# A change to a kernel

A Trainium2 kernel in raw Bass. Each change is traced through the code before it is run; then its result is given, and at the end why.

## The inputs

The reference program's inputs, by name, type and shape:

~~~text
x: float32 [625, 768]
src: int32 [10625]
dst: int32 [10625]
edge_type_3: int32 [10625]
edge_type_34: int32 [10625]
node_type_3: int32 [625]
L0_gnn_W_rel: float32 [34, 768, 768]
L0_gnn_W_root: float32 [768, 768]
L0_gnn_b_rgcn: float32 [768]
L0_gnn_W_gcn: float32 [768, 768]
L0_gnn_b_gcn: float32 [768]
L1_gnn_W1: float32 [768, 768]
L1_gnn_b1: float32 [768]
L1_gnn_W2: float32 [768, 768]
L1_gnn_b2: float32 [768]
L2_gnn_node_emb: float32 [3, 128]
L2_gnn_w_rel1: float32 [3, 896, 896]
L2_gnn_w_root1: float32 [896, 896]
L2_gnn_b1: float32 [896]
L2_gnn_w_rel2: float32 [3, 896, 768]
L2_gnn_w_root2: float32 [896, 768]
L2_gnn_b2: float32 [768]
L2_gnn_w_rel3: float32 [3, 768, 768]
L2_gnn_w_root3: float32 [768, 768]
L2_gnn_b3: float32 [768]
L3_gnn_W: float32 [768, 768]
L3_gnn_b: float32 [768]
~~~

## The kernel

This version passes the check below. Parts that the changes do not touch are left out, as marked.

~~~python
from contextlib import ExitStack
import concourse.bass as bass
from concourse import mybir
ALU = mybir.AluOpType
ACT = mybir.ActivationFunctionType
AX_X = mybir.AxisListType.X
F32 = mybir.dt.float32
F32R = mybir.dt.float32r
F16 = mybir.dt.float16
I32 = mybir.dt.int32
U16 = mybir.dt.uint16
N = 625
NT = 5
NP = N // NT
NPC = NP + 1
NC = NT * NPC
PART = (3 * NPC, 2 * NPC)
BANK = 512
LEFT = BANK - PART[0]
E = 10625
# ... lines 21 to 31 stand in the diff
        nc.clear_and_free_semaphores(made)
        nc.all_engine_barrier()
    ctx.callback(clear)
    def sem(name):
# ... lines 36 to 46 stand in the diff
        sem = semaphores(nc, tag, ctx)
        raw = sb("raw", [EP, 3, EC], I32)
        val = sb("val", [EP, 3, EC], F32)
        node_tile = sb("node_tile", [EP, 2, EC], F32)
        key = sb("key", [EP, EC], F32)
# ... lines 52 to 56 left out
        zeros = sb("zeros", [EP, 1], F32)
        part_cnt = sb("part_cnt", [EP, keys], F16)
        before = sb("before", [EP, keys], F32)
        lower = sb("lower", [EP, EP], F16)
        ones = sb("ones", [EP, 128], F16)
        total_i = sb("total_i", [EP, keys], I32)
        tiles_f = sb("tiles_f", [EP, keys], F32)
        tiles_end = sb("tiles_end", [EP, keys], F32)
        base = sb("base", [EP, keys], F32)
# ... lines 66 to 70 left out
        slot_iota = sb("slot_iota", [EP, SLOT, chunk], F16)
        tile_iota = sb("tile_iota", [EP, slots], F16)
        slot_of = sb("slot_of", [EP, EC], F16)
        loads = sb("loads", [EP, 2, EC], F16)
        is_slot = sb("is_slot", [EP, 2, SLOT, chunk], F16)
# ... lines 76 to 81 stand in the diff
        consts_ready = sem("consts_ready")
        counted = sem("counted")
        summed = sem("summed")
        chunk_ready = sem("chunk_ready")
        chunk_used = sem("chunk_used")
        step = sem("step")
        done = sem("done")
        block = ctx.enter_context(nc.Block())
        @block.sync
# ... lines 91 to 96 stand in the diff
                           allow_small_or_imprecise_dtypes=True).then_inc(consts_ready, 1)
            nc.gpsimd.iota(tile_iota[:], [[1, slots]], base=0, channel_multiplier=0,
                           allow_small_or_imprecise_dtypes=True).then_inc(consts_ready, 1)
            nc.gpsimd.memset(ones[:], 1.0).then_inc(consts_ready, 1)
            nc.gpsimd.memset(zeros[:], 0.0).then_inc(consts_ready, 1)
            nc.gpsimd.memset(lower[:], 1.0).then_inc(consts_ready, 1)
            pool.wait_ge(consts_ready, 5)
            nc.gpsimd.affine_select(out=lower[:], in_=lower[:], compare_op=ALU.is_gt, fill=0.0, base=0,
# ... lines 105 to 110 stand in the diff
            def then(ins):
                chain[0] += 1
                ins.then_inc(step, 1)
                dve.wait_ge(step, chain[0])
# ... lines 115 to 130 left out
            dve.wait_ge(consts_ready, 6)
# ... lines 132 to 135 left out
                                      zeros[:].broadcast_to([EP, keys * EC]), 0.0, ALU.add, ALU.add))
            ends = running[:, :, EC - 1]
            then(v.tensor_copy(part_cnt[:, 0:1], ends[:, 0:1]))
            v.tensor_tensor(part_cnt[:, 1:keys], ends[:, 1:keys], ends[:, 0:keys - 1], ALU.subtract).then_inc(counted, 1)
# ... lines 140 to 150 stand in the diff
                then(v.tensor_scalar(counts[0:1, 0, 0:keys], base[0:1, :], 1.0 / lot, None, ALU.mult))
                then(v.tensor_scalar(counts[0:1, 1, 0:keys], tiles_f[0:1, :], 1.0 / lot, None, ALU.mult))
            then(v.scalar_tensor_tensor(before[:], base[:], float(SLOT), ps_cnt[:, 0, 0:keys], ALU.mult, ALU.add))
            then(v.tensor_scalar(before[:], before[:], 1.0, None, ALU.subtract))
# ... lines 155 to 168 left out
            for n in range(EC // chunk):
# ... lines 170 to 174 left out
                if n == 0:
                    dve.wait_ge(consts_ready, 7)
# ... lines 177 to 182 left out
                last.then_inc(chunk_ready, 1)
# ... lines 184 to 187 left out
        def _(pe):
            pe.wait_ge(consts_ready, 6)
            pe.wait_ge(counted, 1)
            nc.tensor.matmul(ps_cnt[:, 0, 0:keys], lower[:], part_cnt[:], start=True, stop=True)
            nc.tensor.matmul(ps_cnt[:, 1, 0:keys], ones[:, 0:EP], part_cnt[:], start=True, stop=True).then_inc(summed, 1)
            for n in range(EC // chunk):
                pe.wait_ge(chunk_ready, n + 1)
                for c in range(chunk):
                    for i in range(2):
                        last = nc.tensor.matmul(ps_slot[:, i, 0:slots], at_slot[:, n % 2, i, :, c], is_tile[:, n % 2, c, :],
                                                start=(n == 0 and c == 0),
                                                stop=(n == EC // chunk - 1 and c == chunk - 1))
# ... lines 200 to 233 stand in the diff
            return nc.s_assert_within(i, 0, lots - 1, skip_runtime_bounds_check_because="all edges fit slots_of tiles")
        block = ctx.enter_context(nc.Block())
        @block.gpsimd
        def _(pool):
# ... lines 238 to 244 stand in the diff
            def then(ins):
                chain[0] += 1
# ... lines 247 to 253 stand in the diff
                i = lot_number(n)
                dve.wait_ge(onehots_free, i + 1)
                for j in range(lot):
                    at = bass.ds(lot * i + j, 1)
                    v.tensor_scalar(is_src[:, i % ring, j, :], node_iota[:, 0:NP], slot_src[:, at], None, ALU.is_equal)
                    ins = v.tensor_scalar(is_dst[:, i % ring, j, :], node_iota[:], slot_dst[:, at], None, ALU.is_equal)
                ins.then_inc(onehots_ready, 1)
            dve.wait_ge(copied, keys + 2)
            for t in range(1, types):
                before = cnt[:, 0:NT, :] if t == 1 else adj_all[:]
# ... lines 264 to 321 stand in the diff
            sp.dma_start(adj.rearrange("k p c -> p k c"), cnt[:]).then_inc(stored, 16)
            sp.wait_ge(stored, 16)
def newton_rsqrt(v, then, out, d, tmp):
    then(v.tensor_tensor(tmp, out, out, ALU.mult))
    then(v.tensor_tensor(tmp, tmp, d, ALU.mult))
    then(v.tensor_scalar(tmp, tmp, -0.5, 1.5, ALU.mult, ALU.add))
    then(v.tensor_tensor(out, out, tmp, ALU.mult))
def row_statistics(v, stats, x, k):
    half = x.shape[2] // 2
    for i in range(2):
        last = v.bn_stats(stats[:, k, i, :], x[:, k, i * half:(i + 1) * half])
    return last
def normalise(nc, tag, x, h):
    width = x.shape[2]
    with ExitStack() as ctx:
        def sb(name, shape, dt):
            return ctx.enter_context(nc.sbuf_tensor(f"{tag}_{name}", shape, dt))
        sem = semaphores(nc, tag, ctx)
# ... lines 340 to 343 left out
        tmp = sb("tmp", [NP, NT], F32)
        inverted = sem("inverted")
        rooted = sem("rooted")
        step = sem("step")
        block = ctx.enter_context(nc.Block())
        @block.scalar
        def _(act):
            act.wait_ge(inverted, 1)
            nc.scalar.activation(rstd[:], rstd[:], ACT.Sqrt).then_inc(rooted, 1)
        @block.vector
        def _(dve):
            chain = [0]
            def then(ins):
                chain[0] += 1
                ins.then_inc(step, 1)
                dve.wait_ge(step, chain[0])
            v = nc.vector
            for k in range(NT):
                last = row_statistics(v, stats, x, k)
            then(last)
            for k in range(NT):
                last = v.bn_aggr(moments[:, k, :], stats[:, k])
            then(last)
            then(v.tensor_scalar(var[:], moments[:, :, 1], EPS, None, ALU.add))
            v.reciprocal(rstd[:], var[:]).then_inc(inverted, 1)
            dve.wait_ge(rooted, 1)
            newton_rsqrt(v, then, rstd[:], var[:], tmp[:])
            for k in range(NT):
                last = v.tensor_scalar(h[:, k, 0:width], x[:, k, :], moments[:, k, 0:1], rstd[:, k:k + 1],
                                       ALU.subtract, ALU.mult)
            then(last)
            v.tensor_scalar(h[:, :, 0:width], h[:, :, 0:width], 0.0, None, ALU.max)
def load_rows(nc, tag, source, h, parts, types, emb, dinv, adj_all, a):
    width = source.shape[1]
    h_hi, h_lo = parts
    with ExitStack() as ctx:
        def sb(name, shape, dt):
            return ctx.enter_context(nc.sbuf_tensor(f"{tag}_{name}", shape, dt))
        sem = semaphores(nc, tag, ctx)
# ... lines 383 to 392 left out
        block = ctx.enter_context(nc.Block())
        @block.sync
        def _(sp):
            with nc.allow_non_contiguous_dma(reason="five node types per partition"):
                sp.dma_start(type_i[:], types.rearrange("(k p) -> p k", p=NP)).then_inc(types_loaded, 16)
            sp.dma_start(emb_rows[:], emb.unsqueeze(0).broadcast_to([NP, rows, dim])).then_inc(types_loaded, 16)
            for k in range(NT):
                sp.dma_start(h[:, k, 0:width], source[k * NP:(k + 1) * NP, :]).then_inc(loaded[k], 16)
        @block.scalar
        def _(act):
            nc.scalar.preload_act_table(ACT.Sqrt)
            nc.scalar.copy(a[:], adj_all[:])
            act.wait_ge(rows_ready, 1)
            nc.scalar.copy(h_hi[:, :, width:width + dim], h[:, :, width:width + dim]).then_inc(hi_ready, 1)
            for k in range(NT):
                act.wait_ge(rows_ready, k + 2)
                nc.scalar.copy(h_hi[:, k, 0:width], h[:, k, 0:width]).then_inc(hi_ready, 1)
# ... lines 410 to 412 left out
            def then(ins):
                chain[0] += 1
                ins.then_inc(step, 1)
                dve.wait_ge(step, chain[0])
# ... lines 417 to 446 left out
def layer(nc, tag, h, parts, a, width, out_width, bias, w_rel, relations, adj=None, w_root=None, adj_all=None,
# ... lines 448 to 453 left out
    ring = 3
    with ExitStack() as ctx:
        def sb(name, shape, dt):
            return ctx.enter_context(nc.sbuf_tensor(f"{tag}_{name}", shape, dt))
        sem = semaphores(nc, tag, ctx)
        h_hi, h_lo = parts or (None, None)
        a_raw = sb("a_raw", [NP, NT, NC], U16) if mean else None
        ones = sb("ones", [NP, 128], F32R) if mean else None
# ... lines 462 to 474 left out
        tmp = sb("tmp", [NP, NT], F32)
        ps_g = ctx.enter_context(nc.psum_tensor(f"{tag}_ps_g", [128, 2, 2 * BANK], F32))
        ps_o = ctx.enter_context(nc.psum_tensor(f"{tag}_ps_o", [128, 2, 2, BANK], F32))
# ... lines 478 to 494 left out
        inverted = sem("inverted")
        rooted = sem("rooted")
# ... lines 497 to 507 left out
        block = ctx.enter_context(nc.Block())
# ... lines 509 to 538 left out
        def _(pool):
            if mean:
                nc.gpsimd.memset(ones_f[:], 1.0).then_inc(ones_ready, 1)
                pool.wait_ge(ones_ready, 1)
                nc.gpsimd.tensor_copy(ones[:], ones_f[:]).then_inc(ones_ready, 1)
# ... lines 544 to 589 left out
            def then(ins):
                chain[0] += 1
                ins.then_inc(step, 1)
                dve.wait_ge(step, chain[0])
# ... lines 594 to 697 left out
        def _(pe):
            t = nc.tensor
            def products(s):
                for d in range(NT):
# ... lines 702 to 716 left out
                    mm.then_inc(o_summed, 1)
            def over_edges(r, first):
                for f in range(fc):
# ... lines 720 to 731 left out
                    mm.then_inc(g_summed, 1)
            if root:
                for f in range(fc):
                    if f >= 2:
                        pe.wait_ge(g_ready, f - 1)
                    for d in range(NT):
                        at = LEFT + column(d)
                        mm = t.transpose(ps_g[:, f % 2, at:at + NP], h[:, d, f * 128:(f + 1) * 128], ident[0:NP, 0:NP])
                    mm.then_inc(g_summed, 1)
                products(0)
            if mean:
                pe.wait_ge(ones_ready, 2)
                with pe.Fori(0, relations) as r:
                    pe.wait_ge(a_ready, r + 2)
                    pe.wait_ge(g_freed, r * per + 1)
                    for k in range(NT):
                        for p in range(2):
                            at, cols = (LEFT, slice(0, PART[0])) if p == 0 else (BANK, slice(PART[0], NC))
                            mm = t.matmul(ps_g[:, 0, at:at + PART[p]], ones[:], a[:, k, cols],
                                          start=(k == 0), stop=(k == NT - 1))
                    mm.then_inc(g_summed, 1)
                    over_edges(r, 1)
                    products(step_of(r))
# ... lines 755 to 765 stand in the diff
            return ctx.enter_context(nc.sbuf_tensor(f"{tag}_{name}", shape, dt))
        sem = semaphores(nc, tag, ctx)
        node_half = (320, N - 320)
        cols = 3 * UNIT
# ... lines 770 to 781 left out
        cnt = sb("cnt", [u_max, N], F32)
        present = sb("present", [u_max, N], F32)
        zeros = sb("zeros", [u_max, 1], F32)
# ... lines 785 to 792 left out
        rank_hi = sb("rank_hi", [NP, NT, u_max], F32)
        rank_lo = sb("rank_lo", [NP, NT, u_max], F16)
        cnt_hi = sb("cnt_hi", [NP, NT, u_max], F32)
        cnt_lo = sb("cnt_lo", [NP, NT, u_max], F32)
# ... lines 797 to 805 stand in the diff
        empty = sb("empty", [SLOT, u_max, UNIT], F32)
        row_cnt = sb("row_cnt", [SLOT, u_max, UNIT], F32)
# ... lines 808 to 813 stand in the diff
        ps_row = ctx.enter_context(nc.psum_tensor(f"{tag}_ps_row", [SLOT, 2, BANK], F32))
        ps_x = ctx.enter_context(nc.psum_tensor(f"{tag}_ps_x", [128, 2, 256], F32))
        assert u_max <= 2 * per_bank
        loaded = sem("loaded")
        consts_ready = sem("consts_ready")
        nodes_ready = sem("nodes_ready")
        nodes_used = sem("nodes_used")
        counted = sem("counted")
        type_ready = sem("type_ready")
        type_turned = sem("type_turned")
        same_ready = sem("same_ready")
# ... lines 825 to 827 left out
        rows_ready = sem("rows_ready")
        rows_used = sem("rows_used")
        rows_done = sem("rows_done")
# ... lines 831 to 836 stand in the diff
        @block.sync
        def _(sp):
            sp.dma_start(dst_i[:], dst.rearrange("(p c) -> p c", p=EP)).then_inc(loaded, 16)
            sp.wait_ge(lists_copied, 1)
            flat = targets.rearrange("u (t s) -> (u t) s", s=SLOT)
            sp.dma_start(flat[0:128, :], list_rows[:, 0, :]).then_inc(stored, 16)
            sp.dma_start(flat[128:UNIT * u_max, :], list_rows[0:UNIT * u_max - 128, 1, :]).then_inc(stored, 16)
            sp.wait_ge(stored, 32)
        @block.gpsimd
        def _(pool):
            def iota(to, pattern, channel=0, base=0):
                nc.gpsimd.iota(to, pattern, base=base, channel_multiplier=channel,
                               allow_small_or_imprecise_dtypes=True).then_inc(consts_ready, 1)
            iota(node_iota[:], [[1, N]])
            iota(unit_iota[:], [[1, u_max]])
            iota(tile_iota[:], [[1, UNIT]])
# ... lines 853 to 863 stand in the diff
            def then(ins):
                chain[0] += 1
                ins.then_inc(step, 1)
# ... lines 867 to 873 stand in the diff
            then(v.tensor_tensor(is_unit[:], unit_iota[:].unsqueeze(1).broadcast_to([EP, EC, u_max]),
                                 unit[:].unsqueeze(2).broadcast_to([EP, EC, u_max]), ALU.is_equal))
            for c in range(EC):
                if c >= 4:
                    dve.wait_ge(nodes_used, c - 3)
                v.tensor_scalar(is_node[:, c % 4, :], node_iota[:], dst_f[:, c:c + 1], None,
                                ALU.is_equal).then_inc(nodes_ready, 1)
# ... lines 881 to 883 left out
            v.tensor_scalar(type_of[:], type_of[:], float(types - 1), None, ALU.min).then_inc(type_ready, 1)
# ... lines 885 to 889 left out
            v.tensor_scalar(same_type[:], type_of[0:u_max, :], type_col[:], None, ALU.is_equal).then_inc(same_ready, 1)
            dve.wait_ge(counted, 1)
            then(v.tensor_copy(cnt[:, 0:node_half[0]], ps_cnt[:, 0, 0:node_half[0]]))
            v.tensor_copy(cnt[:, node_half[0]:N], ps_cnt[:, 1, 0:node_half[1]]).then_inc(same_ready, 1)
            dve.wait_ge(same_ready, 2)
            then(v.tensor_scalar(present[:], cnt[:], 1.0, None, ALU.min))
            then(v.tensor_tensor_scan(rank[:], present[:], zeros[:].broadcast_to([u_max, N]), 0.0, ALU.add, ALU.add))
            then(v.tensor_scalar(third[:], rank[:, N - 1:N], float(TWO), None, ALU.is_gt))
# ... lines 898 to 903 stand in the diff
            dve.wait_ge(turned, 1)
            then(v.tensor_copy(rank_t[:], ps_t[:, 0, 0:NT * u_max].rearrange("p (k u) -> p k u", k=NT)))
            then(v.tensor_copy(cnt_t[:], ps_t[:, 1, 0:NT * u_max].rearrange("p (k u) -> p k u", k=NT)))
            then(v.tensor_copy(plan[0:1, 1, 0:u_max], ps_x[0:1, 1, 0:u_max]))
# ... lines 908 to 931 stand in the diff
                u0, u1 = bank * per_bank, min(u_max, (bank + 1) * per_bank)
                ps = ps_row[:, bank, 0:(u1 - u0) * cols].rearrange("p (u a t) -> p u a t", a=3, t=UNIT)
                v.tensor_scalar(row_dst[:, u0:u1, :], ps[:, :, 0, :], -1.0, None, ALU.add)
# ... lines 935 to 947 left out
            v.tensor_copy(list_rows[0:UNIT * u_max - 128, 1, :],
                          ps_x[0:UNIT * u_max - 128, 1, 0:SLOT]).then_inc(lists_copied, 1)
        @block.tensor
        def _(pe):
            t = nc.tensor
            for c in range(EC):
# ... lines 954 to 956 left out
                t.matmul(ps_cnt[:, 1, 0:node_half[1]], is_unit[:, c, :], is_node[:, c % 4, node_half[0]:N],
                         start=(c == 0), stop=(c == EC - 1)).then_inc(nodes_used, 1)
            pe.wait_ge(nodes_used, EC)
            t.nop().then_inc(counted, 1)
# ... lines 961 to 966 stand in the diff
            pe.wait_ge(ranked, 1)
            for k in range(NT):
                for i, a in enumerate((rank, type_cnt)):
                    t.transpose(ps_t[:, i, k * u_max:(k + 1) * u_max], a[:, k * NP:(k + 1) * NP], ident[0:u_max, 0:u_max])
            t.transpose(ps_x[0:1, 1, 0:u_max], third[:], ident[0:u_max, 0:u_max]).then_inc(turned, 1)
            for k in range(NT):
# ... lines 973 to 980 stand in the diff
            t.nop().then_inc(rows_done, 1)
            pe.wait_ge(lists_ready, 1)
            flat = row_dst[:].rearrange("p u t -> p (u t)")
            t.transpose(ps_x[:, 0, 0:SLOT], flat[:, 0:128], ident[:])
            t.transpose(ps_x[0:UNIT * u_max - 128, 1, 0:SLOT], flat[:, 128:UNIT * u_max], ident[:]).then_inc(lists_turned, 1)
def add_means(nc, tag, units, w_rel, rows, sums, plan, src_index, slot_dst, row_index, row_inv, targets):
# ... lines 987 to 989 left out
    with ExitStack() as ctx:
        def sb(name, shape, dt):
            return ctx.enter_context(nc.sbuf_tensor(f"{tag}_{name}", shape, dt))
        sem = semaphores(nc, tag, ctx)
# ... lines 994 to 1006 left out
        ps_g = ctx.enter_context(nc.psum_tensor(f"{tag}_ps_g", [128, 2, BANK], F32))
        ps_y = ctx.enter_context(nc.psum_tensor(f"{tag}_ps_y", [SLOT, UNIT, 2, BANK], F32))
# ... lines 1009 to 1045 left out
        block = ctx.enter_context(nc.Block())
        @block.sync
        def _(sp):
            def load(u, first):
                kind = sp.value_load(plan[0:1, 0, bass.ds(u, 1)], min_val=0, max_val=w_rel.shape[0] - 1)
                if not first:
                    sp.wait_ge(picked, u)
                sp.dma_start(list_now[:], targets[bass.ds(u, 1), :].broadcast_to([SLOT, UNIT_COLS])).then_inc(list_loaded, 16)
                for f in range(fc):
                    if not first:
                        sp.wait_ge(w_ready, fc * u - fc + f + 1)
                    sp.dma_start(w_raw[:, f, :], w_rel[bass.ds(kind, 1), f * 128:(f + 1) * 128, :].rearrange("a f o -> f (a o)"))\
                        .then_inc(w_loaded[f], 16)
            load(0, True)
            end = count(sp)
            with sp.Fori(1, end + 1) as u:
                load(nc.s_assert_within(u, 1, units - 1, skip_runtime_bounds_check_because="as above"), False)
            sp.wait_ge(w_loaded[fc - 1], 16 * end + 16)
            sp.sem_inc(waited, 1)
# ... lines 1065 to 1149 left out
        def _(dve):
# ... lines 1151 to 1171 left out
            with dve.Fori(0, count(dve)) as n:
                u = unit(n)
                third = has_third(dve, u)
                def split_g(tiles):
                    per = per_bank(tiles)
                    for f in range(0, fc, per):
                        dve.wait_ge(g_hi_ready, fc * u + f + per)
                        at = slice(0, tiles * SLOT)
                        v.tensor_tensor(g_lo[:, f:f + per, at], sums_in_bank(f // per, tiles),
                                        g_hi[:, f:f + per, at].bitcast(F32), ALU.subtract).then_inc(g_ready, per)
# ... lines 1182 to 1198 left out
        def _(pe):
            t = nc.tensor
            with pe.Fori(0, count(pe)) as n:
                u = unit(n)
                third = has_third(pe, u)
                def sums_and_products(tiles):
# ... lines 1205 to 1208 left out
                    for f in range(fc):
# ... lines 1210 to 1214 left out
                        for j in range(UNIT):
                            for part, e in enumerate((e_hi, e_lo)):
                                mm = t.matmul(sums, e[:, j, f * 128:(f + 1) * 128], pick[:, j, 0:cols],
                                              start=(j == 0 and part == 0), stop=(j == UNIT - 1 and part == 1))
                        if f % per == per - 1:
                            mm.then_inc(g_summed, per)
                    pe.wait_ge(y_ready, 2 * u + 2)
                    for f in range(fc):
                        pe.wait_ge(g_ready, fc * u + f + 3)
                        pe.wait_ge(w_ready, fc * u + f + 1)
                        for j in range(tiles):
                            at = slice(j * SLOT, (j + 1) * SLOT)
                            for g, w in ((g_hi, w_hi), (g_hi, w_lo), (g_lo, w_hi)):
                                for o in range(2):
                                    mm = t.matmul(ps_y[:, j, o, 0:half], g[:, f, at], w[:, f, o * half:(o + 1) * half],
                                                  start=(f == 0 and g is g_hi and w is w_hi),
# ... lines 1231 to 1267 stand in the diff
    rows0 = nc.dram_tensor("rows0", (N, dim), F32, kind="Internal").ap()
    sums0 = nc.dram_tensor("sums0", (N + UNIT_COLS, dim), F32, kind="Internal").ap()
    with ExitStack() as ctx:
        x = ctx.enter_context(nc.sbuf_tensor("x_rows", [NP, NT, dim], F32))
        h = ctx.enter_context(nc.sbuf_tensor("h_rows", [NP, NT, wide], F32))
# ... lines 1273 to 1287 stand in the diff
        with ExitStack() as part:
            def sb(name, shape, dt):
                return part.enter_context(nc.sbuf_tensor(name, shape, dt))
            slot_src = sb("s0_slot_src", [SLOT, UNIT * units], F32)
            slot_dst = sb("s0_slot_dst", [SLOT, UNIT * units], F32)
            src_index = sb("s0_src_index", [SLOT, UNIT * units], I32)
            row_index = sb("s0_row_index", [SLOT, UNIT * units], I32)
            row_inv = sb("s0_row_inv", [SLOT, UNIT * units], F32)
            plan = sb("s0_plan", [1, 4, units], I32)
            with ExitStack() as early:
# ... lines 1298 to 1306 stand in the diff
        a = ctx.enter_context(nc.sbuf_tensor("a", [NP, NT, NC], F32R))
        load_rows(nc, "l0_load", sums0[0:N, :], h, parts, d["node_type_3"], d["L2_gnn_node_emb"], dinv, adj_all, a)
        def gcn(tag, w, b, **how):
            layer(nc, tag, h, parts, a, dim, dim, d[b], d[w], 1, dinv=dinv, **how)
# ... lines 1311 to 1339 left out
~~~

## The check

Each version is built for the chip and then run in the instruction-level simulator with its race detector on. The run must end, and the outputs must be finite and agree with the reference within bounds. A version can fail by a data race, a semaphore race, a deadlock, NaN or inf, wrong values, a read of memory that it has not written, or a refusal by the build. The simulator fills memory that was never written with NaN and refuses most reads of bytes that still belong to an earlier tile. The race detector takes semaphore waits and drains, with what follows from them, as order. Queue order serves between TensorE's matmuls and transposes, except in the row-tile case below; on another engine it does not order a compute instruction's write after an earlier compute instruction's read, whatever the distance. It also counts as data races, when nothing orders them, two engines on one PSUM bank and 32-partition quadrant, reads included; two matmuls from different row tiles of one tiling mode into one bank and quadrant; and two Pool instructions in which different Q7 cores both read or both write the same 16 partitions, the cores being counted from each operand's start partition. A wait on an engine's compute instruction covers its earlier compute instructions. Most reads of SBUF or PSUM bytes last written under another tensor's name are refused, padding included.

## Change 1, to the kernel above

~~~diff
--- before.py
+++ after.py
@@ -21,11 +21,14 @@
 EP = 125
 EC = E // EP
 SLOT = 128
+LOT = 6
+UNIT = 3
+UNIT_COLS = UNIT * SLOT
 EPS = 1e-5
 def column(n_tile):
     return n_tile * NPC
-def slots_of(keys, lot=1):
-    return (E // (lot * SLOT) + keys + (lot > 1)) * lot
+def slots_of(keys, lot):
+    return (E // (lot * SLOT) + keys + 1) * lot
 def semaphores(nc, tag, ctx):
     made = []
     def clear():
@@ -36,11 +39,12 @@
         made.append(nc.alloc_semaphore(f"{tag}_{name}"))
         return made[-1]
     return sem
-def sort_edges(nc, tag, src, dst, etype, keys, lot, slot_src, slot_dst, counts, lots=None, tile_of=None):
+def sort_edges(nc, tag, src, dst, etype, keys, lot, slot_src, slot_dst, counts=None, lots=None, tile_of=None,
+               beside=None):
     slots = slots_of(keys, lot)
     by_tile = tile_of is None
     chunk = 17
-    assert EC % chunk == 0 and slots <= BANK and lot in (1, 3)
+    assert EC % chunk == 0 and slots <= BANK
     with ExitStack() as ctx:
         def sb(name, shape, dt):
             return ctx.enter_context(nc.sbuf_tensor(f"{tag}_{name}", shape, dt))
@@ -76,6 +80,12 @@
         at_slot = sb("at_slot", [EP, 2, 2, SLOT, chunk], F16)
         is_tile = sb("is_tile", [EP, 2, chunk, slots], F16)
         lots_i = sb("lots_i", [EP, keys], I32)
+        if beside is not None:
+            spare = sb("spare", [SLOT, UNIT, beside[3].shape[1]], F32)
+            x_loaded = sem("x_loaded")
+            spare_ready = sem("spare_ready")
+            spare_stored = sem("spare_stored")
+            ident_cleared = sem("ident_cleared")
         ps_cnt = ctx.enter_context(nc.psum_tensor(f"{tag}_ps_cnt", [EP, 2, BANK], F32))
         ps_slot = ctx.enter_context(nc.psum_tensor(f"{tag}_ps_slot", [SLOT, 2, BANK], F32))
         loaded = sem("loaded")
@@ -91,6 +101,13 @@
         def _(sp):
             for i, a in enumerate((src, dst, etype)):
                 sp.dma_start(raw[:, i, :], a.rearrange("(p c) -> p c", p=EP)).then_inc(loaded, 16)
+            if beside is not None:
+                x_dram, x, _, spare_rows = beside
+                sp.dma_start(x[:], x_dram.rearrange("(k p) f -> p k f", p=NP)).then_inc(x_loaded, 16)
+                sp.wait_ge(spare_ready, 1)
+                sp.dma_start(spare_rows.rearrange("(t p) f -> p t f", p=SLOT), spare[:]).then_inc(spare_stored, 16)
+                sp.wait_ge(x_loaded, 16)
+                sp.wait_ge(spare_stored, 16)
         @block.gpsimd
         def _(pool):
             nc.gpsimd.iota(key_iota[:], [[1, keys]], base=0, channel_multiplier=0,
@@ -105,6 +122,13 @@
                                     pattern=[[1, EP]], channel_multiplier=-1).then_inc(consts_ready, 1)
             nc.gpsimd.iota(slot_iota[:], [[1, SLOT], [0, chunk]], base=0, channel_multiplier=0,
                            allow_small_or_imprecise_dtypes=True).then_inc(consts_ready, 1)
+            if beside is not None:
+                ident = beside[2]
+                nc.gpsimd.memset(spare[:], 0.0).then_inc(spare_ready, 1)
+                nc.gpsimd.memset(ident[:], 0.0).then_inc(ident_cleared, 1)
+                pool.wait_ge(ident_cleared, 1)
+                nc.gpsimd.affine_select(out=ident[:], in_=ident[:], compare_op=ALU.not_equal, fill=1.0, base=0,
+                                        pattern=[[-1, 128]], channel_multiplier=1)
         @block.vector
         def _(dve):
             chain = [0]
@@ -140,11 +164,8 @@
             dve.wait_ge(summed, 1)
             then(v.tensor_scalar(total_i[:], ps_cnt[:, 1, 0:keys], float(SLOT - 1), None, ALU.add))
             then(v.tensor_scalar(total_i[:], total_i[:], 7, None, ALU.logical_shift_right))
-            if lot == 1:
-                then(v.tensor_scalar(tiles_f[:], total_i[:], 1.0, None, ALU.max))
-            else:
-                then(v.tensor_scalar(lots_i[:], total_i[:], 1.0 / lot, 1.0 / lot, ALU.mult, ALU.add))
-                then(v.tensor_scalar(tiles_f[:], lots_i[:], 1.0, float(lot), ALU.max, ALU.mult))
+            then(v.tensor_scalar(lots_i[:], total_i[:], 1.0 / lot, (lot - 1) / (2 * lot), ALU.mult, ALU.add))
+            then(v.tensor_scalar(tiles_f[:], lots_i[:], 1.0, float(lot), ALU.max, ALU.mult))
             then(v.tensor_tensor_scan(tiles_end[:], tiles_f[:], zeros[:].broadcast_to([EP, keys]), 0.0, ALU.add, ALU.add))
             then(v.tensor_tensor(base[:], tiles_end[:], tiles_f[:], ALU.subtract))
             if by_tile:
@@ -200,34 +221,24 @@
                 last.then_inc(chunk_used, 1)
             pe.wait_ge(chunk_used, EC // chunk)
             nc.tensor.nop().then_inc(done, 1)
-def build_adjacency(nc, tag, keys, lot, types, slot_src, slot_dst, counts, adj, adj_all, dinv, ident):
-    assert keys % 2 == 0
+def build_adjacency(nc, tag, keys, lot, types, slot_src, slot_dst, counts, adj, adj_all, ident):
     with ExitStack() as ctx:
         def sb(name, shape, dt):
             return ctx.enter_context(nc.sbuf_tensor(f"{tag}_{name}", shape, dt))
         sem = semaphores(nc, tag, ctx)
         node_iota = sb("node_iota", [SLOT, NC], F16)
-        ring = 4
+        ring = 2
         is_src = sb("is_src", [SLOT, ring, lot, NP], F16)
         is_dst = sb("is_dst", [SLOT, ring, lot, NC], F16)
         zeros = sb("zeros", [SLOT, NP], F16)
         cnt = sb("cnt", [NP, keys, NC], U16)
-        total = sb("total", [NP, NT, NC], F32)
-        ones = sb("ones", [NP, 2], F32)
-        deg = sb("deg", [NP, NT], F32)
-        tmp = sb("tmp", [NP, NT], F32)
         ps = ctx.enter_context(nc.psum_tensor(f"{tag}_ps", [NP, 2, 2 * BANK], F32))
-        ps_deg = ctx.enter_context(nc.psum_tensor(f"{tag}_ps_deg", [NP, NT, 2], F32))
         consts_ready = sem("consts_ready")
         onehots_ready = sem("onehots_ready")
         onehots_free = sem("onehots_free")
         counted = sem("counted")
         copied = sem("copied")
         stored = sem("stored")
-        summed = sem("summed")
-        degrees_ready = sem("degrees_ready")
-        inverted = sem("inverted")
-        rooted = sem("rooted")
         step = sem("step")
         lots = slots_of(keys, lot) // lot
         def lot_number(i):
@@ -238,7 +249,6 @@
             nc.gpsimd.iota(node_iota[:], [[1, NC]], base=0, channel_multiplier=0,
                            allow_small_or_imprecise_dtypes=True).then_inc(consts_ready, 1)
             nc.gpsimd.memset(zeros[:], 0.0).then_inc(consts_ready, 1)
-            nc.gpsimd.memset(ones[:], 1.0).then_inc(consts_ready, 1)
         @block.vector
         def _(dve):
             chain = [0]
@@ -247,7 +257,7 @@
                 ins.then_inc(step, 1)
                 dve.wait_ge(step, chain[0])
             v = nc.vector
-            dve.wait_ge(consts_ready, 3)
+            dve.wait_ge(consts_ready, 2)
             first = dve.value_load(counts[0:1, 0, keys - 1:keys], min_val=0, max_val=lots - 1)
             last = dve.value_load(counts[0:1, 1, keys - 1:keys], min_val=1, max_val=lots)
             with dve.Fori(0, first + last) as n:
@@ -264,58 +274,49 @@
                 then(v.tensor_tensor(adj_all[:], before, cnt[:, t * NT:(t + 1) * NT, :], ALU.add))
             for k in range(NT):
                 own = adj_all[:, k, column(k):column(k) + NP]
-                last = v.tensor_tensor(own, own, ident[0:NP, 0:NP], ALU.add)
-            then(last)
-            v.tensor_copy(total[:], adj_all[:]).then_inc(summed, 1)
-            dve.wait_ge(degrees_ready, 1)
-            then(v.tensor_copy(deg[:], ps_deg[:, :, 0]))
-            v.reciprocal(dinv[:], deg[:]).then_inc(inverted, 1)
-            dve.wait_ge(rooted, 1)
-            newton_rsqrt(v, then, dinv[:], deg[:], tmp[:])
+                v.tensor_tensor(own, own, ident[0:NP, 0:NP], ALU.add)
         @block.tensor
         def _(pe):
             t = nc.tensor
-            pe.wait_ge(consts_ready, 3)
+            pe.wait_ge(consts_ready, 2)
             t.nop().then_inc(onehots_free, ring)
+            def count_key(key, b):
+                pe.wait_ge(copied, key + 1)
+                for at in (LEFT, BANK):
+                    t.matmul(ps[:, b, at:at + 2], zeros[:], zeros[:, 0:2], start=True, stop=False)
+                first = pe.value_load(counts[0:1, 0, bass.ds(key, 1)], min_val=0, max_val=lots - 1)
+                number = pe.value_load(counts[0:1, 1, bass.ds(key, 1)], min_val=1, max_val=lots)
+                with pe.Fori(first, first + number) as n:
+                    i = lot_number(n)
+                    pe.wait_ge(onehots_ready, i + 1)
+                    for j in range(lot):
+                        for h in range(2):
+                            cols = slice(0, PART[0]) if h == 0 else slice(PART[0], NC)
+                            at = LEFT if h == 0 else BANK
+                            mm = t.matmul(ps[:, b, at:at + PART[h]], is_src[:, i % ring, j, :],
+                                          is_dst[:, i % ring, j, cols], start=False, stop=False, skip_group_check=True)
+                    mm.then_inc(onehots_free, 1)
+                for at in (LEFT, BANK):
+                    mm = t.matmul(ps[:, b, at:at + 2], zeros[:], zeros[:, 0:2], start=False, stop=True)
+                mm.then_inc(counted, 1)
             with pe.Fori(0, keys // 2) as pair:
                 for b in range(2):
-                    key = 2 * pair + b
-                    pe.wait_ge(copied, key + 1)
-                    for at in (LEFT, BANK):
-                        t.matmul(ps[:, b, at:at + 2], zeros[:], zeros[:, 0:2], start=True, stop=False)
-                    first = pe.value_load(counts[0:1, 0, bass.ds(key, 1)], min_val=0, max_val=lots - 1)
-                    number = pe.value_load(counts[0:1, 1, bass.ds(key, 1)], min_val=1, max_val=lots)
-                    with pe.Fori(first, first + number) as n:
-                        i = lot_number(n)
-                        pe.wait_ge(onehots_ready, i + 1)
-                        for j in range(lot):
-                            for h in range(2):
-                                cols = slice(0, PART[0]) if h == 0 else slice(PART[0], NC)
-                                at = LEFT if h == 0 else BANK
-                                mm = t.matmul(ps[:, b, at:at + PART[h]], is_src[:, i % ring, j, :],
-                                              is_dst[:, i % ring, j, cols], start=False, stop=False, skip_group_check=True)
-                        mm.then_inc(onehots_free, 1)
-                    for at in (LEFT, BANK):
-                        mm = t.matmul(ps[:, b, at:at + 2], zeros[:], zeros[:, 0:2], start=False, stop=True)
-                    mm.then_inc(counted, 1)
-            pe.wait_ge(summed, 1)
-            for d in range(NT):
-                for k in range(NT):
-                    last = t.matmul(ps_deg[:, d, :], total[:, k, column(d):column(d) + NP], ones[:],
-                                    start=(k == 0 and d == 0), stop=(k == NT - 1 and d == NT - 1),
-                                    skip_group_check=True)
-            last.then_inc(degrees_ready, 1)
+                    count_key(2 * pair + b, b)
+            if keys % 2:
+                count_key(keys - 1, 0)
         @block.scalar
         def _(act):
-            nc.scalar.preload_act_table(ACT.Sqrt)
+            nc.scalar.preload_act_table(ACT.Copy)
             nc.scalar.nop().then_inc(copied, 2)
+            def copy_key(key, b):
+                act.wait_ge(counted, key + 1)
+                nc.scalar.copy(cnt[:, bass.ds(key, 1), :].rearrange("p k c -> p (k c)"),
+                               ps[:, b, LEFT:LEFT + NC]).then_inc(copied, 1)
             with act.Fori(0, keys // 2) as pair:
                 for b in range(2):
-                    act.wait_ge(counted, 2 * pair + b + 1)
-                    nc.scalar.copy(cnt[:, bass.ds(2 * pair + b, 1), :].rearrange("p k c -> p (k c)"),
-                                   ps[:, b, LEFT:LEFT + NC]).then_inc(copied, 1)
-            act.wait_ge(inverted, 1)
-            nc.scalar.activation(dinv[:], dinv[:], ACT.Sqrt).then_inc(rooted, 1)
+                    copy_key(2 * pair + b, b)
+            if keys % 2:
+                copy_key(keys - 1, 0)
         @block.sync
         def _(sp):
             sp.wait_ge(copied, keys + 2)
@@ -755,11 +756,9 @@
             elif relations:
                 over_edges(0, 0)
                 products(0)
-UNIT = 3
-UNIT_COLS = UNIT * SLOT
 TWO = 2 * SLOT
 def plan_units(nc, tag, dst, types, tile_of, lots, slot_src, slot_dst, units, src_index, row_index, row_inv, targets,
-               plan):
+               plan, dinv):
     u_max = units
     with ExitStack() as ctx:
         def sb(name, shape, dt):
@@ -797,9 +796,9 @@
         node_num = sb("node_num", [NP, NT], F32)
         slot_iota = sb("slot_iota", [NP, SLOT, u_max], F16)
         tile_iota = sb("tile_iota", [NP, UNIT], F32)
-        is_slot = sb("is_slot", [NP, SLOT, u_max], F16)
-        is_tile = sb("is_tile", [NP, u_max, UNIT], F32)
-        load = sb("load", [NP, u_max, 3, UNIT], F16)
+        is_slot = sb("is_slot", [NP, 2, SLOT, u_max], F16)
+        is_tile = sb("is_tile", [NP, 2, u_max, UNIT], F32)
+        load = sb("load", [NP, 2, u_max, 3, UNIT], F16)
         ident = sb("ident", [128, 128], F32)
         spare = sb("spare", [SLOT, UNIT], F32)
         row_dst = sb("row_dst", [SLOT, u_max, UNIT], F32)
@@ -808,6 +807,9 @@
         row_f = sb("row_f", [SLOT, u_max, UNIT], F32)
         list_rows = sb("list_rows", [128, 2, SLOT], F32)
         flags = sb("flags", [1, u_max], F32)
+        ones = sb("ones", [u_max, 2], F32)
+        deg = sb("deg", [NP, NT], F32)
+        tmp = sb("tmp", [NP, NT], F32)
         ps_cnt = ctx.enter_context(nc.psum_tensor(f"{tag}_ps_cnt", [u_max, 2, BANK], F32))
         ps_t = ctx.enter_context(nc.psum_tensor(f"{tag}_ps_t", [NP, 2, BANK], F32))
         per_bank = BANK // cols
@@ -831,6 +833,9 @@
         lists_ready = sem("lists_ready")
         lists_turned = sem("lists_turned")
         lists_copied = sem("lists_copied")
+        degrees_summed = sem("degrees_summed")
+        inverted = sem("inverted")
+        rooted = sem("rooted")
         stored = sem("stored")
         step = sem("step")
         block = ctx.enter_context(nc.Block())
@@ -853,11 +858,17 @@
             iota(node_num[:], [[NP, NT]], channel=1, base=1)
             iota(spare[:], [[SLOT, UNIT]], channel=1, base=N)
             nc.gpsimd.memset(zeros[:], 0.0).then_inc(consts_ready, 1)
+            nc.gpsimd.memset(ones[:], 1.0).then_inc(consts_ready, 1)
             nc.gpsimd.memset(ident[:], 0.0).then_inc(consts_ready, 1)
-            pool.wait_ge(consts_ready, 7)
+            pool.wait_ge(consts_ready, 8)
             nc.gpsimd.affine_select(out=ident[:], in_=ident[:], compare_op=ALU.not_equal, fill=1.0, base=0,
                                     pattern=[[-1, 128]], channel_multiplier=1).then_inc(consts_ready, 1)
             iota(slot_iota[:], [[1, SLOT], [0, u_max]])
+        @block.scalar
+        def _(act):
+            nc.scalar.preload_act_table(ACT.Sqrt)
+            act.wait_ge(inverted, 1)
+            nc.scalar.activation(dinv[:], dinv[:], ACT.Sqrt).then_inc(rooted, 1)
         @block.vector
         def _(dve):
             chain = [0]
@@ -867,7 +878,7 @@
                 dve.wait_ge(step, chain[0])
             v = nc.vector
             dve.wait_ge(loaded, 16)
-            dve.wait_ge(consts_ready, 8)
+            dve.wait_ge(consts_ready, 9)
             then(v.tensor_copy(dst_f[:], dst_i[:]))
             then(v.tensor_scalar(unit_i[:], tile_of[:], 1.0 / UNIT, -1.0 / UNIT, ALU.mult, ALU.add))
             then(v.tensor_copy(unit[:], unit_i[:]))
@@ -898,6 +909,10 @@
             then(v.tensor_scalar(rank[:], rank[:], -1.0 - (4 * SLOT - 1), None, ALU.add))
             then(v.tensor_tensor(rank[:], rank[:], present[:], ALU.mult))
             then(v.tensor_scalar(rank[:], rank[:], float(4 * SLOT - 1), None, ALU.add))
+            dve.wait_ge(degrees_summed, 1)
+            then(v.tensor_scalar(deg[:], ps_x[0:NP, 0, SLOT:SLOT + 2 * NT].rearrange("p (k a) -> p k a", a=2)[:, :, 0], 1.0,
+                                 None, ALU.add))
+            v.reciprocal(dinv[:], deg[:]).then_inc(inverted, 1)
             dve.wait_ge(type_counted, 1)
             then(v.tensor_copy(type_cnt[:, 0:node_half[0]], ps_cnt[:, 0, 0:node_half[0]]))
             v.tensor_copy(type_cnt[:, node_half[0]:N], ps_cnt[:, 1, 0:node_half[1]]).then_inc(ranked, 1)
@@ -908,24 +923,27 @@
             then(v.tensor_tensor_scan(flags[:], ps_x[0:1, 1, 0:u_max], zeros[0:1, :].broadcast_to([1, u_max]), 0.0,
                                       ALU.add, ALU.add))
             then(v.tensor_copy(plan[0:1, 2, 0:u_max], flags[:]))
+            dve.wait_ge(rooted, 1)
+            newton_rsqrt(v, then, dinv[:], deg[:], tmp[:])
             for whole, high, low in ((rank_t, rank_hi, rank_lo), (cnt_t, cnt_hi, cnt_lo)):
                 then(v.tensor_copy(rank_ti[:], whole[:]))
                 then(v.tensor_scalar(hi_i[:], rank_ti[:], 7, None, ALU.logical_shift_right))
                 then(v.tensor_scalar(lo_i[:], rank_ti[:], SLOT - 1, None, ALU.bitwise_and))
                 then(v.tensor_copy(high[:], hi_i[:]))
                 then(v.tensor_copy(low[:], lo_i[:]))
-            dve.wait_ge(consts_ready, 9)
+            dve.wait_ge(consts_ready, 10)
             for k in range(NT):
-                if k:
-                    dve.wait_ge(rows_used, k)
-                then(v.tensor_tensor(is_tile[:], tile_iota[:].unsqueeze(1).broadcast_to([NP, u_max, UNIT]),
-                                     rank_hi[:, k, :].unsqueeze(2).broadcast_to([NP, u_max, UNIT]), ALU.is_equal))
-                v.tensor_scalar(load[:, :, 0, :], is_tile[:], node_num[:, k:k + 1], None, ALU.mult)
-                v.tensor_tensor(load[:, :, 1, :], is_tile[:],
-                                cnt_hi[:, k, :].unsqueeze(2).broadcast_to([NP, u_max, UNIT]), ALU.mult)
-                v.tensor_tensor(load[:, :, 2, :], is_tile[:],
-                                cnt_lo[:, k, :].unsqueeze(2).broadcast_to([NP, u_max, UNIT]), ALU.mult)
-                v.tensor_tensor(is_slot[:], slot_iota[:], rank_lo[:, k, :].unsqueeze(1).broadcast_to([NP, SLOT, u_max]),
+                if k >= 2:
+                    dve.wait_ge(rows_used, k - 1)
+                here = is_tile[:, k % 2]
+                def over_tiles(a):
+                    return a[:, k, :].unsqueeze(2).broadcast_to([NP, u_max, UNIT])
+                then(v.tensor_tensor(here, tile_iota[:].unsqueeze(1).broadcast_to([NP, u_max, UNIT]),
+                                     over_tiles(rank_hi), ALU.is_equal))
+                v.tensor_scalar(load[:, k % 2, :, 0, :], here, node_num[:, k:k + 1], None, ALU.mult)
+                v.tensor_tensor(load[:, k % 2, :, 1, :], here, over_tiles(cnt_hi), ALU.mult)
+                v.tensor_tensor(load[:, k % 2, :, 2, :], here, over_tiles(cnt_lo), ALU.mult)
+                v.tensor_tensor(is_slot[:, k % 2], slot_iota[:], rank_lo[:, k, :].unsqueeze(1).broadcast_to([NP, SLOT, u_max]),
                                 ALU.is_equal).then_inc(rows_ready, 1)
             dve.wait_ge(rows_done, 1)
             for bank in range(2):
@@ -961,6 +979,11 @@
             pe.wait_ge(type_ready, 1)
             t.transpose(ps_x[0:u_max, 0, 0:1], type_of[0:1, :], ident[0:1, 0:1]).then_inc(type_turned, 1)
             pe.wait_ge(same_ready, 2)
+            for k in range(NT):
+                at = SLOT + 2 * k
+                mm = t.matmul(ps_x[0:NP, 0, at:at + 2], cnt[:, k * NP:(k + 1) * NP], ones[:], start=True, stop=True)
+            mm.then_inc(degrees_summed, 1)
+            pe.wait_ge(same_ready, 2)
             t.matmul(ps_cnt[:, 0, 0:node_half[0]], same_type[:], cnt[:, 0:node_half[0]], start=True, stop=True)
             t.matmul(ps_cnt[:, 1, 0:node_half[1]], same_type[:], cnt[:, node_half[0]:N],
                      start=True, stop=True).then_inc(type_counted, 1)
@@ -973,8 +996,8 @@
                 pe.wait_ge(rows_ready, k + 1)
                 for u in range(u_max):
                     at = u % per_bank * cols
-                    mm = t.matmul(ps_row[:, u // per_bank, at:at + cols], is_slot[:, :, u],
-                                  load[:, u].rearrange("p a t -> p (a t)"), start=(k == 0 and u % per_bank == 0),
+                    mm = t.matmul(ps_row[:, u // per_bank, at:at + cols], is_slot[:, k % 2, :, u],
+                                  load[:, k % 2, u].rearrange("p a t -> p (a t)"), start=(k == 0 and u % per_bank == 0),
                                   stop=(k == NT - 1 and u in (per_bank - 1, u_max - 1)), skip_group_check=True)
                 mm.then_inc(rows_used, 1)
             pe.wait_ge(rows_used, NT)
@@ -1231,37 +1254,12 @@
                                                   stop=(f == fc - 1 and g is g_lo))
                         mm.then_inc(w_used, 1)
                 if_third(pe, third, sums_and_products)
-def setup(nc, x_dram, x, ident, spare_rows):
-    with ExitStack() as ctx:
-        sem = semaphores(nc, "setup", ctx)
-        zeros = ctx.enter_context(nc.sbuf_tensor("setup_zeros", [SLOT, UNIT, spare_rows.shape[1]], F32))
-        x_loaded = sem("x_loaded")
-        cleared = sem("cleared")
-        ident_cleared = sem("ident_cleared")
-        spare_stored = sem("spare_stored")
-        block = ctx.enter_context(nc.Block())
-        @block.vector
-        def _(dve):
-            nc.vector.memset(zeros[:], 0.0).then_inc(cleared, 1)
-        @block.sync
-        def _(sp):
-            sp.dma_start(x[:], x_dram.rearrange("(k p) f -> p k f", p=NP)).then_inc(x_loaded, 16)
-            sp.wait_ge(cleared, 1)
-            sp.dma_start(spare_rows.rearrange("(t p) f -> p t f", p=SLOT), zeros[:]).then_inc(spare_stored, 16)
-            sp.wait_ge(x_loaded, 16)
-            sp.wait_ge(spare_stored, 16)
-        @block.gpsimd
-        def _(pool):
-            nc.gpsimd.memset(ident[:], 0.0).then_inc(ident_cleared, 1)
-            pool.wait_ge(ident_cleared, 1)
-            nc.gpsimd.affine_select(out=ident[:], in_=ident[:], compare_op=ALU.not_equal, fill=1.0, base=0,
-                                    pattern=[[-1, 128]], channel_multiplier=1)
 def gnn_kernel(nc, d, out):
     dim = d["x"].shape[1]
     wide = dim + d["L2_gnn_node_emb"].shape[1]
     types0 = d["L0_gnn_W_rel"].shape[0]
     types2 = d["L2_gnn_w_rel1"].shape[0]
-    keys2 = types2 * NT + types2 * NT % 2
+    keys2 = types2 * NT
     units = slots_of(types0, UNIT) // UNIT
     adj2 = nc.dram_tensor("adj2", (keys2, NP, NC), U16, kind="Internal").ap()
     targets = nc.dram_tensor("targets", (units, UNIT_COLS), F32, kind="Internal").ap()
@@ -1273,15 +1271,15 @@
         ident = ctx.enter_context(nc.sbuf_tensor("ident", [128, 128], F32))
         adj_all = ctx.enter_context(nc.sbuf_tensor("adj_all", [NP, NT, NC], U16))
         dinv = ctx.enter_context(nc.sbuf_tensor("dinv", [NP, NT], F32))
-        setup(nc, d["x"], x, ident, sums0[N:N + UNIT_COLS, :])
         with ExitStack() as part:
             def sb(name, shape, dt):
                 return part.enter_context(nc.sbuf_tensor(name, shape, dt))
-            slot_src = sb("s2_slot_src", [SLOT, slots_of(keys2, UNIT)], F32)
-            slot_dst = sb("s2_slot_dst", [SLOT, slots_of(keys2, UNIT)], F32)
+            slot_src = sb("s2_slot_src", [SLOT, slots_of(keys2, LOT)], F32)
+            slot_dst = sb("s2_slot_dst", [SLOT, slots_of(keys2, LOT)], F32)
             counts = sb("s2_counts", [1, 2, keys2], I32)
-            sort_edges(nc, "s2_sort", d["src"], d["dst"], d["edge_type_3"], keys2, UNIT, slot_src, slot_dst, counts)
-            build_adjacency(nc, "s2_build", keys2, UNIT, types2, slot_src, slot_dst, counts, adj2, adj_all, dinv, ident)
+            sort_edges(nc, "s2_sort", d["src"], d["dst"], d["edge_type_3"], keys2, LOT, slot_src, slot_dst, counts,
+                       beside=(d["x"], x, ident, sums0[N:N + UNIT_COLS, :]))
+            build_adjacency(nc, "s2_build", keys2, LOT, types2, slot_src, slot_dst, counts, adj2, adj_all, ident)
         normalise(nc, "n0", x, h)
         layer(nc, "l0_root", h, None, None, dim, dim, d["L0_gnn_b_rgcn"], None, 0, w_root=d["L0_gnn_W_root"], ident=ident,
               store_first=rows0, store_to=sums0[0:N, :])
@@ -1298,9 +1296,9 @@
                 lots = early.enter_context(nc.sbuf_tensor("s0_lots", [EP, types0], F32))
                 tile_of = early.enter_context(nc.sbuf_tensor("s0_tile_of", [EP, EC], F32))
                 sort_edges(nc, "s0_sort", d["src"], d["dst"], d["edge_type_34"], types0, UNIT, slot_src, slot_dst,
-                           None, lots, tile_of)
+                           lots=lots, tile_of=tile_of)
                 plan_units(nc, "s0_plan", d["dst"], types0, tile_of, lots, slot_src, slot_dst, units, src_index,
-                           row_index, row_inv, targets, plan)
+                           row_index, row_inv, targets, plan, dinv)
             add_means(nc, "l0_means", units, d["L0_gnn_W_rel"], rows0, sums0, plan, src_index, slot_dst, row_index,
                       row_inv, targets)
         parts = [ctx.enter_context(nc.sbuf_tensor(f"h_{part}", [NP, NT, wide], F32R)) for part in ("hi", "lo")]
~~~

### Trace

1. Hunks in order.
   - Constants: `LOT = 6` is added, `UNIT` moves up, and `slots_of` loses its lot-1 form.
   - `sort_edges`: takes `beside`. It adds `spare` and four semaphores. Sync DMAs `x` and stores the spare rows, Pool builds `ident`, and the rounding term changes.
   - `build_adjacency`: `ring` goes from 4 to 2, the degree work goes, and an odd last key is handled.
   - `plan_units`: `is_slot`, `is_tile` and `load` double. `ones`, `deg`, `tmp`, three semaphores and a ScalarE block arrive, with degree matmuls into `ps_x`. Pool counts rise by one.
   - `setup` is removed, `keys2` loses its padding, and the callers change.

2. Rounding of lots. `(lot - 1) / (2 * lot)` is 1/3 for lot 3, the old number, so the int conversion must round to nearest: 2 tiles give 1.0 and 4 give 1.667, which must become 2. For lot 6 the term is 5/12. One tile gives 0.583, so 1; six give 1.417, so 1; seven give 1.583, so 2. Zero gives 0.417, so 0, and `max 1.0` makes it one lot. The starts are multiples of 6, so scaling by 1/6 comes within rounding of an integer.

3. Can the lots overrun? `slots_of` gives (10625 // 768 + keys + 1) * 6 = (14 + keys) * 6. Each key takes at most floor(count/768) + 1 lots, so the sum is at most 13 + keys. With three types, as an example, keys is 15 and slots is 174. That fits one bank in `ps_slot` and is exact in F16. The SLOT*tile values near 22000 are exact in F32.

4. `beside`. Who writes `spare` before the DMA? `nc.gpsimd.memset(spare[:], 0.0).then_inc(spare_ready, 1)` writes all of it, and sync holds `sp.wait_ge(spare_ready, 1)`. Its shape [128, 3, dim] matches the 384 rows rearranged. `x_loaded` and `spare_stored` are each waited to 16 before the block ends, ahead of the clear. The `ident` memset is waited through `ident_cleared` before `affine_select`. That last instruction has no increment and ends its block, exactly as in `setup`. The first reader of `ident` is in the next context, behind the barrier. `consts_ready` gets no new increment here, so the DVE waits 6 and 7 keep their meaning.

5. Ring of two in the adjacency. The PE nop raises `onehots_free` to 2. DVE waits 1, 2 and 3 for lots 0, 1 and 2. Value 3 comes from lot 0's last matmul, so half 0 is rewritten only after it was read. In the middle, i = 7 waits 8, which is 2 plus lots 0 to 5, and the half was last read by lot 5. At the end PE has consumed every lot up to first + last of key 14. The one-hots hold 2*6 tiles against 4*3 before, so the bytes are equal.

6. Odd last key, 15 keys. The pair loop runs 7 times, keys 0 to 13, and `count_key(14, 0)` follows. It waits `copied` at 15. `copied` starts at 2 and key 12's copy brings it to 15, and key 12 was bank pair 0's last user. ACT then waits `counted` at 15 and copies, reaching 17 = keys + 2, which DVE and sync await. The other pair is being copied from different banks meanwhile. `cnt`, `adj2` and `counts` all have 15 keys, so every row is written before the store.

7. Removed waits here. `consts_ready` now has two Pool increments and the waits are for 2. Each `adj_all` add uses `then`, so the `own` additions follow their producer. They touch disjoint column blocks, and `adj_all` is next used in a later context. The table preload names Copy; the Trainium skill's ScalarE page says copy is among the fillers in every table set. No printed line suggests a refusal.

8. Pool counts in `plan_units`. Five iotas plus `zeros`, `ones` and `ident` make 8, matching `pool.wait_ge(consts_ready, 8)`. `affine_select` makes 9 and `slot_iota` makes 10, matching both DVE waits.

9. Are the new degrees the same quantity? `cnt` is unit by node counts of destinations. `lhsT = cnt[:, k*125:(k+1)*125]` times ones gives the in-degree of node k*125 + p on partition p. Adding 1.0 stands for the identity in the old `total`. The old sum over source partitions of column d was the same in-degree. Both operands are F32 with K = u_max and an output of [125, 2]. The values are small integers.

10. Does the write to `ps_x` collide? Its 2*256 F32 columns are one 2 KiB bank, and the new columns are 128 to 137. PE writes them after `same_ready` 2. The first of those increments comes from `same_type`, whose operand `type_col` derives from the earlier transpose; the copying lines are left out. DVE then does not read `ps_x` until `degrees_summed`. Its read of `ps_x` is closed by `then`. PE's next write to that bank, the `third` transpose, waits `ranked`, which a later DVE copy raises. In between PE writes `ps_cnt`, another bank.

11. Do the `start=True` flags hurt? The Trainium skill's PSUM page says the first matmul flag clears bits over the bank, not data. Each of the five groups is a single matmul, so nothing has to accumulate across a clear. All operands start at partition 0, so no different row tile appears.

12. Could `ones` or `cnt` be unready? `same_ready` 2 comes from the second `cnt` copy, after the first was waited. DVE itself had passed `consts_ready` 9, which covers the Pool memset of `ones`.

13. `dinv` handoff. The reciprocal raises `inverted`, ACT roots in place and raises `rooted`, and DVE waits before `newton_rsqrt`. `deg` is complete by its `then`. No reader of `dinv` is printed between the old and the new place: `l0_root` is not given it, and `load_rows` comes later.

14. Double buffer by k. k = 0 and 1 need no wait, as they use separate halves. k = 2 waits `rows_used` 1 and k = 4 waits 3. Does this also order DVE's rewrite of `is_tile` half 0 after its own reads? PE waited `rows_ready` 1, raised by the last instruction of k = 0, and that covers the earlier reads; `rows_used` carries it back. The PE indices `k % 2` agree.

15. Space. The plan's PSUM is 2 + 2 + 2 + 1 banks, under 8, and the build loses a bank. The SBUF growth is chiefly one more `is_slot` half, 256*u_max bytes, near 16 KiB at sixty units. The total cannot be formed from the printed lines, though the printed tensors leave wide room.

16. No fault stands. The riskiest new access is the degree matmul into the shared `ps_x` bank, closed by `pe.wait_ge(same_ready, 2)` before it and `pe.wait_ge(ranked, 1)` after the DVE read. The remaining doubt lies in left-out tensors and in space. The forecast is a pass.

Verdict before the run: it passes the check (chance of passing: 86 in 100).

### Result

The version passed the check.

## Why change 1 passed

A near version failed with a data race:

~~~text
PsumBankConflict: PSUM bank conflict (core 0): PE WRITE(s0_plan_ps_x) and the earlier DVE READ(s0_plan_ps_x) both use PSUM bank 6, partitions 0-31, and nothing orders them: the earlier instruction is DVE instruction #609 and engine PE is only synchronized with DVE instructions through #608.
[cut]
~~~

From that version to this one:

~~~diff
--- before.py
+++ after.py
@@ -910,11 +910,11 @@
             then(v.tensor_tensor(rank[:], rank[:], present[:], ALU.mult))
             then(v.tensor_scalar(rank[:], rank[:], float(4 * SLOT - 1), None, ALU.add))
-            dve.wait_ge(type_counted, 1)
-            then(v.tensor_copy(type_cnt[:, 0:node_half[0]], ps_cnt[:, 0, 0:node_half[0]]))
-            v.tensor_copy(type_cnt[:, node_half[0]:N], ps_cnt[:, 1, 0:node_half[1]]).then_inc(ranked, 1)
             dve.wait_ge(degrees_summed, 1)
             then(v.tensor_scalar(deg[:], ps_x[0:NP, 0, SLOT:SLOT + 2 * NT].rearrange("p (k a) -> p k a", a=2)[:, :, 0], 1.0,
                                  None, ALU.add))
             v.reciprocal(dinv[:], deg[:]).then_inc(inverted, 1)
+            dve.wait_ge(type_counted, 1)
+            then(v.tensor_copy(type_cnt[:, 0:node_half[0]], ps_cnt[:, 0, 0:node_half[0]]))
+            v.tensor_copy(type_cnt[:, node_half[0]:N], ps_cnt[:, 1, 0:node_half[1]]).then_inc(ranked, 1)
             dve.wait_ge(turned, 1)
             then(v.tensor_copy(rank_t[:], ps_t[:, 0, 0:NT * u_max].rearrange("p (k u) -> p k u", k=NT)))
~~~

The easiest break is the shared `ps_x` bank. DVE reads the degree sums there with `v.tensor_scalar(deg[:], ps_x[0:NP, 0, ...` and PE later transposes `third` into `ps_x[0:1, 1, 0:u_max]`. `ps_x` holds 2*256 F32 columns, 2 KiB, so both lie in one bank, and partition 0 is in quadrant 0-31. PE's last wait on DVE before that transpose, and the only one after its degree matmuls that can cover the read, is `pe.wait_ge(ranked, 1)`; the repeated `pe.wait_ge(same_ready, 2)` counts increments from before the read.

In this version the degree read stands before the second `type_cnt` copy that raises `ranked`. By the check's own rule a wait on an engine's compute instruction covers its earlier compute instructions, so `ranked` also covers the read, which its `then` has in any case closed.

The near version raised `ranked` first and read `ps_x` afterwards. `ranked` then said nothing about that read. The message fits: DVE #609 is likely the degree read and #608 the copy carrying `ranked`, and the PE write is likely the `third` transpose, though the message names only the tensor. The rule that two engines may not meet unordered in one bank and quadrant comes from the check's text and from the Trainium skill's PSUM page, which reports a hardware error and wrong data for such a pair. The near version on a chip: not run.

Before the read, `degrees_summed` orders the PE write.

The trace in hindsight. The forecast was right. Step 10 decided it: it named the degree read, the `third` transpose as PE's next write to that bank, and `ranked` raised by a later DVE copy, which is the order the near version lacked.

Recounted: (13 + 15 + 1) * 6 = 174 slots; `copied` goes from 2 to 15 before key 14 and to 17 after it; Pool reaches 8, 9 and 10; PSUM takes 2 + 2 + 2 + 1 = 7 banks, which agrees with bank 6 in the message.

Step 10 left `type_col` to unprinted lines, steps 3 and 6 took three types as an example, and step 15 called the SBUF room wide without a sum. The pass settles space for the build, and the unprinted order as far as the simulator checks it.

To carry over. When a new PSUM read goes into a bank that TensorE writes again later, check that the read is, or stands before, the compute instruction on its engine whose increment TensorE waits for, since of that engine's compute instructions such a wait covers only that one and earlier ones.
